# A change to a kernel

A Trainium2 kernel in raw Bass. Each change is traced through the code before it is run; then its result is given, and at the end why.

## The kernel

This version passes the check below. Parts that the changes do not touch are left out, as marked.

~~~python
from contextlib import ExitStack
import concourse.bass as bass
from concourse import mybir
ALU = mybir.AluOpType
ACT = mybir.ActivationFunctionType
F32 = mybir.dt.float32
F32R = mybir.dt.float32r
U32 = mybir.dt.uint32
AX_X = mybir.AxisListType.X
P = 128
HALF = 512
CHUNK = 32
LN_EPS, RMS_EPS = 1e-5, 1e-6
XN_MAX = 60000.0
# ... lines 15 to 21 stand in the diff
    "dve": {"stats": 0, "normalise": 9, "widen": 10, "split_z": 22, "route": 15, "coef": 26,
            "split_w1": 24, "bias": 31, "scale_w2": 31},
    "pool": {"rstd": 2},
# ... lines 25 to 33 stand in the diff
    "pool": {"rms": 30, "affine": 31},
    "sp": {"store": 8},
}
def macaron_kernel(nc, x, wpack, gate_w, proj, vecs, rope, out):
    B, N, D = x.shape
    E = gate_w.shape[1]
    F = (wpack.shape[2] - 1) // (2 + 1 / P)
    F = int(round(F))
    FT = F // P
    NT = N // P
# ... lines 44 to 46 left out
    PASSES = 2 * B
# ... lines 48 to 52 left out
    assert D == P and N == 2 * HALF and PACK == 2 * F + FT + 1
    H = vecs.shape[1] - 4 - 3
    DH = D // H
    with ExitStack() as ctx:
        def sb(name, shape, dt=F32):
            return ctx.enter_context(nc.sbuf_tensor(name, shape, dt))
        def sem(name):
            return ctx.enter_context(nc.semaphore(name))
        hid_ps = ctx.enter_context(nc.psum_tensor("hid_ps", [P, 2, N], F32))
        y_ps = ctx.enter_context(nc.psum_tensor("y_ps", [P, N], F32))
        aux_ps = ctx.enter_context(nc.psum_tensor("aux_ps", [P, N], F32))
        xt = sb("xt", [P, B, NT, D])
        ident = sb("ident", [P, P])
# ... lines 66 to 72 stand in the diff
        rope_sb = sb("rope_sb", [P, 2, N])
        head_eye = sb("head_eye", [P, DH])
        mix_sb = sb("mix_sb", [P, H, DH])
        in_chunk = sb("in_chunk", [P, N])
        cum_cap = sb("cum_cap", [P, NCH])
        w_sb = sb("w_sb", [P, 2, TOP, PACK])
        f_stat = sb("f_stat", [P, NT, 6])
# ... lines 80 to 82 left out
        f_tok = sb("f_tok", [P, NT, D])
# ... lines 84 to 101 left out
        m_var = sb("m_var", [P, 2, NT])
        m_inv = sb("m_inv", [P, 2, NT])
        m_gain = sb("m_gain", [P, NT])
        m_shift = sb("m_shift", [P, NT])
        m_tok = sb("m_tok", [P, NT, D])
        PAD = 3
        xs = sb("xs", [P, PAD + N])
# ... lines 109 to 115 stand in the diff
        alpha = sb("alpha", [P, N])
        small = sb("small", [P, 2, NCH])
        small_e = sb("small_e", [P, 2, NCH])
        cumd = sb("cumd", [P, NCH])
        ncd = sb("ncd", [P, NCH])
        carry = sb("carry", [P, NCH])
        carry_p = sb("carry_p", [P, NCH])
        va = sb("va", [P, N])
        vb = sb("vb", [P, N])
        u = sb("u", [P, N])
        state = sb("state", [P, N])
        gated = sb("gated", [P, N])
# ... lines 128 to 131 left out
        x_in = [sem(f"x_in{b}") for b in range(B)]
        x_in_tail = sem("x_in_tail")
        proj_in, rope_in, small_in, vecs_in = sem("proj_in"), sem("rope_in"), sem("small_in"), sem("vecs_in")
        w1_head_in, w1_head_hi, w1_head_lo = sem("w1_head_in"), sem("w1_head_hi"), sem("w1_head_lo")
        w1_in = [[sem(f"w1_in{i}_{k}") for k in range(TOP)] for i in range(2)]
        w2_in = [sem(f"w2_in{i}") for i in range(2)]
        out_done = sem("out_done")
        made_ident, made_const, made_proj, made_mix = (
            sem("made_ident"), sem("made_const"), sem("made_proj"), sem("made_mix"))
        f_stats_step, f_aggr_done = sem("f_stats_step"), sem("f_aggr_done")
        f_var_eps, f_rstd_done, f_norm_done = sem("f_var_eps"), sem("f_rstd_done"), sem("f_norm_done")
        f_rstd_head, zwide_up = sem("f_rstd_head"), sem("zwide_up")
        f_turned, zt_ready, zwide_ready = sem("f_turned"), sem("zt_ready"), sem("zwide_ready")
        logits_up, logits_read, top_ready = sem("logits_up"), sem("logits_read"), sem("top_ready")
        index_ready, diff_ready, tanh_ready, coef_ready = (
            sem("index_ready"), sem("diff_ready"), sem("tanh_ready"), sem("coef_ready"))
        zhi_ready, zlo_ready = sem("zhi_ready"), sem("zlo_ready")
        w1_hi_ready, w1_lo_ready = sem("w1_hi_ready"), sem("w1_lo_ready")
        w2_hi_ready, w2_lo_ready = sem("w2_hi_ready"), sem("w2_lo_ready")
        hid_hi_ready, hid_lo_ready = sem("hid_hi_ready"), sem("hid_lo_ready")
        bias2a_ready, bias2_ready, w2_scaled = sem("bias2a_ready"), sem("bias2_ready"), sem("w2_scaled")
        hid_up, hid_ready, hid_used = sem("hid_up"), sem("hid_ready"), sem("hid_used")
        yt_ready, y_turned, x_updated = sem("yt_ready"), sem("y_turned"), sem("x_updated")
        m_stats_step, m_aggr_done, m_pool_step = sem("m_stats_step"), sem("m_aggr_done"), sem("m_pool_step")
        m_affine_ready, m_norm_done, x_plus_h = sem("m_affine_ready"), sem("m_norm_done"), sem("x_plus_h")
        m_turned, xs_ready, xs_clipped, conv_step = (
            sem("m_turned"), sem("xs_ready"), sem("xs_clipped"), sem("conv_step"))
        silu_tanh, silu_done = sem("silu_tanh"), sem("silu_done")
        silu_hi_done, silu_lo_done, proj_hi_ready = sem("silu_hi_done"), sem("silu_lo_done"), sem("proj_hi_ready")
        dt_up, dt_exp, dt_ln, dt_done = sem("dt_up"), sem("dt_exp"), sem("dt_ln"), sem("dt_done")
        decay_sum, decay_done, dstep_done, first_done = (
# ... lines 163 to 170 stand in the diff
            sem("gate_up"), sem("gate_tanh"), sem("heads_up"), sem("gated_done"), sem("out_up"), sem("x_mixed"))
# ... lines 172 to 178 stand in the diff
            return sum(by_parts(s) for s in range(slot + 1))
# ... lines 180 to 189 stand in the diff
            if offset_by_parts is None:
                offset_by_parts = offset
            return [s for s in range(PASSES * SLOTS)
                    if tick == TICKS * s + (offset_by_parts if by_parts(s) else offset)]
        def split_at(tick, offset):
            return [s for s in slot_at(tick, offset) if by_parts(s)]
        block = ctx.enter_context(nc.Block())
        @block.sync
        def _(sp):
            def load_x(b):
                sp.dma_start(xt[:, b, :, :], x[b].rearrange("(t p) d -> p t d", p=P)).then_inc(x_in[b], 16)
            def load_experts(q):
# ... lines 202 to 206 left out
                for k in range(TOP):
                    e = sp.value_load(top_i[0:1, k:k + 1], min_val=0, max_val=E - 1)
                    src.append(wpack[bass.ds(e, 1), :, :].rearrange("e p n -> p (e n)"))
# ... lines 210 to 222 left out
            for tick in range(LAST):
                for q in after_pass(tick, AFTER["sp"]["store"]):
                    if q >= B:
                        for i, tiles in enumerate(parts_of(q, NT)):
                            sp.wait_ge(x_updated, 2 * q + (2 if q < PASSES - 1 else 1 + i))
                            sp.dma_start(out[q - B].rearrange("(t p) d -> p t d", p=P)[:, tiles, :],
                                         xt[:, q - B, tiles, :]).then_inc(out_done, 16)
                for q in before_pass(tick, BEFORE["sp"]["load"]):
                    load_experts(q)
            sp.wait_ge(out_done, 16 * (B + 1))
        @block.gpsimd
        def _(pool):
            nc.gpsimd.memset(ident[:, :], 0.0).then_inc(made_ident, 1)
            pool.wait_ge(made_ident, 1)
            nc.gpsimd.affine_select(out=ident[:, :], in_=ident[:, :], compare_op=ALU.not_equal, fill=1.0,
# ... lines 238 to 244 left out
            pool.dma_start(proj_sb[:, :, :], proj.rearrange("p (k n) -> p k n", n=P)).then_inc(proj_in, 16)
            pool.dma_start(rope_sb[:, :, :], rope.rearrange("k p n -> p k n")).then_inc(rope_in, 16)
            def rstd_of(q, tiles, step, done):
                nc.gpsimd.tensor_scalar(f_ve[:, tiles], f_mv[:, tiles, 1], LN_EPS, None, ALU.add).then_inc(f_var_eps, 1)
                pool.wait_ge(f_var_eps, step)
                nc.gpsimd.tensor_tensor(f_rstd[:, tiles], f_ve[:, tiles], neg_half[:, 0, tiles],
                                        ALU.pow).then_inc(done, 1)
            def pass_rstd(q):
                if q == 0:
                    pool.wait_ge(f_aggr_done, NT // 2)
                    rstd_of(q, slice(0, NT // 2), 1, f_rstd_head)
                    pool.wait_ge(f_aggr_done, NT)
                    rstd_of(q, slice(NT // 2, NT), 2, f_rstd_done)
                else:
                    pool.wait_ge(f_aggr_done, NT * (q + 1))
                    pool.wait_ge(f_norm_done, NT * q)
                    rstd_of(q, slice(0, NT), q + 2, f_rstd_done)
            def mixer_rms(b):
                pool.wait_ge(m_aggr_done, NT * (b + 1))
                nc.gpsimd.tensor_scalar(m_var[:, 0, :], m_mv[:, :, 1], LN_EPS, None, ALU.add).then_inc(m_pool_step, 1)
                nc.gpsimd.tensor_scalar(m_var[:, 1, :], m_mv[:, :, 1], 1.0 + RMS_EPS, LN_EPS * RMS_EPS,
                                        ALU.mult, ALU.add).then_inc(m_pool_step, 1)
# ... lines 267 to 271 left out
            def mixer_affine(b):
# ... lines 273 to 276 left out
                nc.gpsimd.tensor_tensor(m_shift[:, :], m_mv[:, :, 0], m_inv[:, 0, :],
                                        ALU.mult).then_inc(m_pool_step, 1)
                pool.wait_ge(m_pool_step, POOL_STEPS * b + 4)
                nc.gpsimd.tensor_scalar(m_shift[:, :], m_shift[:, :], -1.0, None,
                                        ALU.mult).then_inc(m_affine_ready, 1)
# ... lines 282 to 287 left out
            before, after = BEFORE["pool"], AFTER["pool"]
            for tick in range(LAST):
                for q in before_pass(tick, before["rstd"], 2):
                    pass_rstd(q)
                for b in mixer_at(tick, after["rms"]):
                    mixer_rms(b)
                for b in mixer_at(tick, after["affine"]):
                    mixer_affine(b)
        @block.scalar
        def _(act):
            def turn_z(q):
# ... lines 299 to 302 left out
                nc.scalar.activation(f_feat, aux_ps[:, :], ACT.Copy, accum_out=zsum[:, :]).then_inc(zt_ready, 1)
                act.wait_ge(zt_ready, q + 1)
                if q >= 2:
                    act.wait_ge(hid_up, SLOTS * (q - 1))
                nc.scalar.activation(z_hi[:, q % 2, :], f_feat, ACT.Copy).then_inc(zhi_ready, 1)
            def read_logits(q):
# ... lines 309 to 311 left out
                logits = aux_ps[:, 0:E] if q else y_ps[:, HALF:HALF + E]
                nc.scalar.activation(logit[:, :], logits, ACT.Copy).then_inc(logits_read, 1)
# ... lines 314 to 316 left out
            def split_w1(q):
                if q >= 2:
                    act.wait_ge(hid_up, SLOTS * (q - 1))
                for k in range(TOP):
                    head = P if q == 0 and k == 0 else 0
                    if head:
                        act.wait_ge(w1_head_in, 16)
                        nc.scalar.activation(w1_hi[:, 0, 0, 0:head], w_sb[:, 0, 0, 0:head],
                                             ACT.Copy).then_inc(w1_head_hi, 1)
                    act.wait_ge(w1_in[q % 2][k], 16 * (q // 2 + 1))
                    nc.scalar.activation(w1_hi[:, q % 2, k, head:], w_sb[:, q % 2, k, head:F],
                                         ACT.Copy).then_inc(w1_hi_ready, 1)
            def gelu(slot):
                q, t = divmod(slot, SLOTS)
# ... lines 331 to 333 left out
                k, f = divmod(t, FT)
# ... lines 335 to 337 left out
            def split_hid(slot):
# ... lines 339 to 341 left out
                nc.scalar.activation(hid_hi[:, slot % 2, :], hid[:, slot % HBUF, :],
                                     ACT.Copy).then_inc(hid_hi_ready, 1)
            def split_w2(q):
# ... lines 345 to 349 left out
                for k in range(TOP if n else 0):
                    nc.scalar.activation(w2_hi[:, q % 2, k, 0:n], w_sb[:, q % 2, k, W2_AT:W2_AT + n], ACT.Copy,
                                         scale=coef[:, q % 2, k:k + 1]).then_inc(w2_hi_ready, 1)
            def pass_out(q):
# ... lines 354 to 356 left out
                for i, cols in enumerate(parts_of(q, N)):
                    act.wait_ge(hid_used, SLOTS * (q + 1) + i)
                    nc.scalar.activation(yt[:, cols], y_ps[:, cols], ACT.Identity,
                                         bias=bias2[:, q % 2, :]).then_inc(yt_ready, 1)
            def mixer_scale(b):
# ... lines 362 to 364 left out
                nc.scalar.activation(xs[:, PAD:], aux_ps[:, :], ACT.Copy, scale=norm_scale).then_inc(xs_ready, 1)
# ... lines 366 to 382 left out
            def mixer_silu_hi(b):
                act.wait_ge(silu_done, b + 1)
                if b:
                    act.wait_ge(gate_up, b)
                nc.scalar.activation(silu_hi[:, :], silu[:, :], ACT.Copy).then_inc(silu_hi_done, 1)
            def mixer_dt(b):
                nc.scalar.preload_act_table_set("natural_log_exp_and_others")
                act.wait_ge(dt_up, b + 1)
                if b:
                    act.wait_ge(u_ready, b)
                nc.scalar.activation(dt_t[:, :], aux_ps[:, :], ACT.Exp, bias=dt_bias).then_inc(dt_exp, 1)
# ... lines 394 to 399 stand in the diff
                if b:
                    act.wait_ge(final_done, b)
                nc.scalar.activation(alpha[:, :], dstep[:, :], ACT.Exp).then_inc(alpha_exp, 1)
                act.wait_ge(first_done, b + 1)
                act.wait_ge(small_done, b + 1)
                nc.scalar.activation(small_e[:, :, :], small[:, :, :], ACT.Exp).then_inc(small_exp, 1)
                nc.scalar.preload_act_table_set("gelu_and_others")
            def mixer_gate(b):
                act.wait_ge(gate_up, b + 1)
                if b:
                    act.wait_ge(out_up, 2 * b)
                nc.scalar.activation(gated[:, :], aux_ps[:, :], ACT.Tanh, scale=0.5).then_inc(gate_tanh, 1)
# ... lines 412 to 420 left out
            act.wait_ge(made_const, 6)
            before, after = BEFORE["act"], AFTER["act"]
            for tick in range(LAST):
                for slot in slot_at(tick, 0):
                    gelu(slot)
                if tick == 1:
# ... lines 427 to 433 stand in the diff
                    mixer_silu(b)
                for q in after_pass(tick, after["out"]):
                    pass_out(q)
                for q in before_pass(tick, before["turn"]):
                    turn_z(q)
                for q in before_pass(tick, before["logits"]):
                    read_logits(q)
                for q in before_pass(tick, before["tanh"]):
                    top_tanh(q)
                for q in before_pass(tick, before["split_w1"]):
                    split_w1(q)
                for q in before_pass(tick, before["split_w2"]):
                    split_w2(q)
                for b in mixer_at(tick, after["scale"]):
                    mixer_scale(b)
                for b in mixer_at(tick, after["residual"]):
                    mixer_residual(b)
                for b in mixer_at(tick, after["tap"]):
                    mixer_tap(b)
                for b in mixer_at(tick, after["silu_hi"]):
# ... lines 454 to 459 stand in the diff
                    mixer_gate(b)
        @block.tensor
        def _(pe):
            def up(slot):
                q, t = divmod(slot, SLOTS)
                k, f = divmod(t, FT)
# ... lines 466 to 473 left out
                rows = slice(f * P, (f + 1) * P)
                hi, lo = w1_hi[:, q % 2, k, rows], w1_lo[:, q % 2, k, rows]
                for w, z, first, end in ((hi, z_hi, True, False), (hi, z_lo, False, False), (lo, z_hi, False, True)):
                    if t == 0 and z is z_lo:
                        pe.wait_ge(zlo_ready, q + 1)
                    if slot == 0 and w is lo:
                        pe.wait_ge(w1_head_lo, 1)
                    elif (slot == 1 or f == 0) and w is lo:
                        pe.wait_ge(w1_lo_ready, TOP * q + k + 1)
                    for h in range(2):
                        cols = slice(h * HALF, (h + 1) * HALF)
                        last = nc.tensor.matmul(hid_ps[:, slot % 2, cols], w, z[:, q % 2, cols],
                                                start=first, stop=end)
                last.then_inc(hid_up, 1)
            def down(slot):
                q, t = divmod(slot, SLOTS)
                k, f = divmod(t, FT)
# ... lines 491 to 496 left out
                if by_parts(slot):
                    rows = slice(f * P, (f + 1) * P)
                    hi, lo = w2_hi[:, q % 2, k, rows], w2_lo[:, q % 2, k, rows]
                    h_hi, h_lo = hid_hi[:, slot % 2, :], hid_lo[:, slot % 2, :]
                    terms = [(hi, h_hi, hid_hi_ready), (lo, h_hi, None), (hi, h_lo, hid_lo_ready)]
# ... lines 502 to 505 left out
                for i, (wt, src, ready) in enumerate(terms):
                    if ready:
                        pe.wait_ge(ready, split_slots(slot))
                    for half in range(2):
                        cols = slice(half * HALF, (half + 1) * HALF)
                        end = i == len(terms) - 1
                        last = nc.tensor.matmul(y_ps[:, cols], wt, src[:, cols], start=t == 0 and i == 0,
                                                stop=t == SLOTS - 1 and end)
# ... lines 514 to 526 stand in the diff
                    if t % (NT // 2) == 0:
                        free(t // (NT // 2))
                    pe.wait_ge(tile_ready, before + t + 1)
# ... lines 530 to 546 stand in the diff
                    if q == PASSES - 1:
                        pe.wait_ge(yt_ready, q + 1 + half)
                    for t in range(half * NT // 2, (half + 1) * NT // 2):
                        cols = slice(t * P, (t + 1) * P)
# ... lines 551 to 557 stand in the diff
                    pe.wait_ge(silu_hi_done, b + 1)
                    if b == 0:
                        pe.wait_ge(made_proj, 3)
                for half in range(2):
                    free(half)
                    cols = slice(half * HALF, (half + 1) * HALF)
                    for wt, z, first, end in ((proj_hi, silu_hi, True, False), (proj_lo, silu_hi, False, False),
                                              (proj_hi, silu_lo, False, True)):
                        if w == 0 and half == 0 and z is silu_lo:
                            pe.wait_ge(silu_lo_done, b + 1)
                        last = nc.tensor.matmul(aux_ps[:, cols], wt[:, w, :], z[:, cols], start=first, stop=end)
# ... lines 569 to 599 stand in the diff
            for t in range(NT):
                pe.wait_ge(f_norm_done, t + 1)
                last = nc.tensor.matmul(y_ps[:, 0:P], f_tok[:, t, :], ones[:, :], start=t == 0, stop=t == NT - 1)
            last.then_inc(zwide_up, 1)
            pe.wait_ge(small_in, 16)
            pe.wait_ge(zwide_ready, 1)
            nc.tensor.matmul(y_ps[:, HALF:HALF + E], zsum_wide[:, :], gate_sb[:, :],
# ... lines 607 to 611 left out
            before, after = BEFORE["pe"], AFTER["pe"]
            for tick in range(LAST):
                for slot in slot_at(tick, 0):
                    up(slot)
                for slot in slot_at(tick, SLOT["down"], SLOT["down_parts"]):
                    down(slot)
                for q in after_pass(tick, after["turn_y"]):
                    post(q)
                for q in before_pass(tick, before["norm"]):
                    pre_norm(q)
                for q in before_pass(tick, before["route"]):
                    pre_route(q)
                for b in mixer_at(tick, after["norm"]):
                    mixer_norm(b)
                for b in mixer_at(tick, after["dt"]):
# ... lines 627 to 634 stand in the diff
                    mixer_heads(b)
                for b in mixer_at(tick, after["out"]):
                    mixer_out(b)
        @block.vector
        def _(dve):
            V = nc.vector
            def pass_stats(q):
                b = q % B
                if q < B:
                    dve.wait_ge(x_in[b], 16)
                else:
                    dve.wait_ge(x_mixed, 2 * (b + 1))
# ... lines 647 to 656 left out
            def pass_normalise(q):
# ... lines 658 to 661 left out
                for t in range(NT):
# ... lines 663 to 666 left out
                    V.tensor_scalar(f_tok[:, t, :], xt[:, q % B, t, :], f_mv[:, t, 0:1], f_rstd[:, t:t + 1],
                                    ALU.subtract, ALU.mult).then_inc(f_norm_done, 1)
# ... lines 669 to 687 left out
            def widen_sum(q):
                dve.wait_ge(zt_ready, q + 1)
                if q:
                    dve.wait_ge(logits_up, q)
                V.tensor_scalar(zsum_wide[:, :], ones[:, :], zsum[:, 0:1], None, ALU.mult).then_inc(zwide_ready, 1)
            def route(q):
                dve.wait_ge(logits_read, q + 1)
# ... lines 695 to 702 left out
            def coefficients(q):
                dve.wait_ge(tanh_ready, q + 1)
                for k in range(TOP):
                    V.tensor_scalar(coef[:, q % 2, k:k + 1], top_t[:, :], 0.25 if k == 0 else -0.25, 0.25,
                                    ALU.mult, ALU.add).then_inc(coef_ready, 1)
            def scale_w2(q):
# ... lines 709 to 711 left out
                for k in range(TOP):
                    if n:
                        dve.wait_ge(w2_hi_ready, TOP * sum(split_of(p) > 0 for p in range(q)) + k + 1)
                        V.scalar_tensor_tensor(w2_lo[:, q % 2, k, 0:n], w_sb[:, q % 2, k, W2_AT:W2_AT + n],
                                               coef[:, q % 2, k:k + 1], w2_hi[:, q % 2, k, 0:n].bitcast(F32),
                                               ALU.mult, ALU.subtract).then_inc(w2_lo_ready, 1)
                    if n < F:
                        w2 = w_sb[:, q % 2, k, W2_AT + n:W2_AT + F]
                        V.tensor_scalar(w2, w2, coef[:, q % 2, k:k + 1], None, ALU.mult).then_inc(w2_scaled, 1)
# ... lines 721 to 726 left out
            def out_bias(q):
# ... lines 728 to 730 left out
                V.tensor_scalar(bias2a[:, :], b2[0], coef[:, q % 2, 0:1], None, ALU.mult).then_inc(bias2a_ready, 1)
                dve.wait_ge(bias2a_ready, q + 1)
                V.scalar_tensor_tensor(bias2[:, q % 2, :], b2[1], coef[:, q % 2, 1:2], bias2a[:, :],
                                       ALU.mult, ALU.add).then_inc(bias2_ready, 1)
            def update_x(q):
                xb = xt[:, q % B, :, :].rearrange("p t d -> p (t d)")
                for half in range(2):
                    cols = slice(half * HALF, (half + 1) * HALF)
                    dve.wait_ge(y_turned, 2 * q + 1 + half)
                    V.tensor_tensor(xb[:, cols], aux_ps[:, cols], xb[:, cols], ALU.add).then_inc(x_updated, 1)
            def mixer_stats(b):
                dve.wait_ge(x_updated, 2 * (b + 1))
# ... lines 743 to 749 left out
            def mixer_normalise(b):
# ... lines 751 to 754 left out
                for t in range(NT):
                    V.tensor_scalar(m_tok[:, t, :], xt[:, b, t, :], m_mv[:, t, 0:1], m_inv[:, 1, t:t + 1],
                                    ALU.subtract, ALU.mult).then_inc(m_norm_done, 1)
            def mixer_clip(b):
                dve.wait_ge(xs_ready, b + 1)
                V.tensor_scalar(xs[:, PAD:], xs[:, PAD:], XN_MAX, -XN_MAX, ALU.min, ALU.max).then_inc(xs_clipped, 1)
            def mixer_conv(b, k):
                dve.wait_ge(conv_step, 4 * b + k)
                V.scalar_tensor_tensor(xc[:, :], xs[:, k:k + N], conv_w[:, k:k + 1], xc[:, :],
                                       ALU.mult, ALU.add).then_inc(conv_step, 1)
            def mixer_silu(b):
                dve.wait_ge(silu_tanh, b + 1)
                V.scalar_tensor_tensor(silu[:, :], silu[:, :], 1.0, xc[:, :],
                                       ALU.add, ALU.mult).then_inc(silu_done, 1)
            def mixer_silu_lo(b):
                dve.wait_ge(silu_hi_done, b + 1)
                if b:
                    dve.wait_ge(gate_up, b)
                V.tensor_tensor(silu_lo[:, :], silu[:, :], silu_hi[:, :].bitcast(F32),
                                ALU.subtract).then_inc(silu_lo_done, 1)
            def mixer_decay(b):
# ... lines 776 to 778 left out
                V.tensor_tensor_scan(decay[:, :], in_chunk[:, :], dt_t[:, :], 0.0,
                                     ALU.mult, ALU.add).then_inc(decay_sum, 1)
# ... lines 781 to 787 left out
            def mixer_carry_decay(b):
# ... lines 789 to 791 left out
                V.tensor_scalar(small[:, 0, :], first_of(decay), -1.0, None, ALU.mult).then_inc(first_done, 1)
                V.tensor_tensor_scan(cumd[:, :], last_of(decay), cum_cap[:, :], 0.0,
                                     ALU.add, ALU.min).then_inc(cumd_done, 1)
                dve.wait_ge(cumd_done, b + 1)
                V.tensor_scalar(ncd[:, :], cumd[:, :], cumd[:, 0:1], DECAY_MAX,
                                ALU.subtract, ALU.min).then_inc(ncd_done, 1)
                dve.wait_ge(ncd_done, b + 1)
# ... lines 799 to 805 stand in the diff
                dve.wait_ge(v_rot, b + 1)
                V.tensor_tensor(u[:, :], va[:, :], dt_t[:, :], ALU.mult).then_inc(u_ready, 1)
            def mixer_cos(b):
                for half in range(2):
                    cols = slice(half * HALF, (half + 1) * HALF)
                    dve.wait_ge(v_up, 2 * b + 1 + half)
# ... lines 812 to 822 stand in the diff
                dve.wait_ge(alpha_done, b + 1)
                dve.wait_ge(u_ready, b + 1)
                if b:
                    dve.wait_ge(heads_up, 2 * b)
                V.tensor_tensor_scan(state[:, :], alpha[:, :], u[:, :], 0.0, ALU.mult, ALU.add).then_inc(local_done, 1)
            def mixer_scan2(b):
                dve.wait_ge(local_done, b + 1)
                dve.wait_ge(small_exp, b + 1)
                V.tensor_tensor_scan(carry[:, 1:NCH], last_of(state)[:, 0:NCH - 1], small_e[:, 1, 1:NCH], 0.0,
                                     ALU.add, ALU.mult).then_inc(carry_done, 1)
                dve.wait_ge(carry_done, b + 1)
                V.tensor_tensor(carry_p[:, 1:NCH], carry[:, 1:NCH], small_e[:, 0, 1:NCH],
                                ALU.mult).then_inc(carry_scaled, 1)
# ... lines 836 to 839 left out
                V.tensor_tensor_scan(state[:, :], alpha[:, :], u[:, :], 0.0, ALU.mult, ALU.add).then_inc(final_done, 1)
            def mixer_gated(b):
                dve.wait_ge(gate_tanh, b + 1)
                for half in range(2):
                    cols = slice(half * HALF, (half + 1) * HALF)
                    dve.wait_ge(heads_up, 2 * b + 1 + half)
                    V.scalar_tensor_tensor(gated[:, cols], gated[:, cols], 1.0, aux_ps[:, cols],
                                           ALU.add, ALU.mult).then_inc(gated_done, 1)
            def mixer_add(b):
                dve.wait_ge(x_plus_h, NT * (b + 1))
                xb = xt[:, b, :, :].rearrange("p t d -> p (t d)")
                for half in range(2):
                    cols = slice(half * HALF, (half + 1) * HALF)
                    dve.wait_ge(out_up, 2 * b + 1 + half)
                    V.tensor_tensor(xb[:, cols], aux_ps[:, cols], xb[:, cols], ALU.add).then_inc(x_mixed, 1)
# ... lines 855 to 867 stand in the diff
            dve.wait_ge(zwide_up, 1)
            V.tensor_copy(zsum_wide[:, :], y_ps[:, 0:P]).then_inc(zwide_ready, 1)
            route(0)
            pass_stats(1)
            split_z(0)
            coefficients(0)
            dve.wait_ge(proj_in, 16)
            flat = proj_sb[:, :, :].rearrange("p k n -> p (k n)")
            V.tensor_scalar(flat, flat, 0.5, None, ALU.mult).then_inc(made_proj, 1)
# ... lines 877 to 881 left out
            before, after = BEFORE["dve"], AFTER["dve"]
            for tick in range(LAST):
                for slot in split_at(tick, SLOT["lo"]):
# ... lines 885 to 888 left out
                for q in before_pass(tick, before["stats"], 2):
                    pass_stats(q)
                for q in before_pass(tick, before["normalise"], 2):
                    pass_normalise(q)
                for q in after_pass(tick, after["update"]):
                    update_x(q)
                for b in mixer_at(tick, after["stats"]):
                    mixer_stats(b)
                for q in before_pass(tick, before["widen"]):
                    widen_sum(q)
                for q in before_pass(tick, before["split_z"]):
                    split_z(q)
                for q in before_pass(tick, before["route"]):
                    route(q)
                for q in before_pass(tick, before["coef"]):
                    coefficients(q)
                for q in before_pass(tick, before["split_w1"]):
                    split_w1(q)
                for q in before_pass(tick, before["scale_w2"]):
                    scale_w2(q)
                for q in before_pass(tick, before["bias"]):
                    out_bias(q)
                for b in mixer_at(tick, after["normalise"]):
                    mixer_normalise(b)
                for b in mixer_at(tick, after["clip"]):
                    mixer_clip(b)
                for k in range(1, 4):
                    for b in mixer_at(tick, after[f"conv{k}"]):
                        mixer_conv(b, k)
                for b in mixer_at(tick, after["silu"]):
                    mixer_silu(b)
                for b in mixer_at(tick, after["silu_lo"]):
                    mixer_silu_lo(b)
                for b in mixer_at(tick, after["cos"]):
                    mixer_cos(b)
                for b in mixer_at(tick, after["sin"]):
                    mixer_sin(b)
                for b in mixer_at(tick, after["decay"]):
                    mixer_decay(b)
                for b in mixer_at(tick, after["dstep"]):
                    mixer_dstep(b)
                for b in mixer_at(tick, after["carry"]):
                    mixer_carry_decay(b)
                for b in mixer_at(tick, after["u"]):
                    mixer_input(b)
                for b in mixer_at(tick, after["u2"]):
                    mixer_times_dt(b)
                for b in mixer_at(tick, after["scan"]):
                    mixer_scan(b)
                for b in mixer_at(tick, after["scan2"]):
                    mixer_scan2(b)
                for b in mixer_at(tick, after["gated"]):
                    mixer_gated(b)
                for b in mixer_at(tick, after["add"]):
                    mixer_add(b)
def kernel(L0_attn_x, L0_attn_norm_scale, L0_attn_conv_w, L0_attn_conv_b, L0_attn_in_proj_w, L0_attn_dt_bias,
           L0_attn_head_mix, L0_attn_out_proj_w, L0_ffn_gate_w, L0_ffn_w1, L0_ffn_b1, L0_ffn_w2, L0_ffn_b2):
    import numpy as np
    import concourse.bacc as bacc
    from concourse.bass_utils import run_bass_kernel_spmd
    def arr(a):
        return np.ascontiguousarray(np.asarray(a))
    x = arr(L0_attn_x)
    B, N, D = x.shape
    H = L0_attn_head_mix.shape[0]
    dh = D // H
    E, _, F = L0_ffn_w1.shape
    ft = F // D
    w2 = arr(L0_ffn_w2).reshape(E, ft, D, D).transpose(0, 2, 1, 3).reshape(E, D, F)
# ... lines 958 to 974 stand in the diff
    nc = bacc.Bacc("TRN2", target_bir_lowering=False, num_devices=1)
    aps = []
    for name in list(ins):
        a = ins[name] = np.ascontiguousarray(ins[name])
        aps.append(nc.dram_tensor(name, a.shape, mb.dt.from_np(a.dtype), kind="ExternalInput").ap())
    res = nc.dram_tensor("out_dram", x.shape, mb.dt.float32, kind="ExternalOutput").ap()
# ... lines 981 to 983 left out
~~~

## The check

Each version is built for the chip and then run in the instruction-level simulator with its race detector on. The run must end, and the outputs must be finite and agree with the reference within bounds. A version can fail by a data race, a semaphore race, a deadlock, NaN or inf, wrong values, a read of memory that it has not written, or a refusal by the build. The simulator fills memory that was never written with NaN and refuses most reads of bytes that still belong to an earlier tile. The race detector takes semaphore waits and drains, with what follows from them, as order. Queue order serves between TensorE's matmuls and transposes, except in the row-tile case below; on another engine it does not order a compute instruction's write after an earlier compute instruction's read, whatever the distance. It also counts as data races, when nothing orders them, two engines on one PSUM bank and 32-partition quadrant, reads included; two matmuls from different row tiles of one tiling mode into one bank and quadrant; and two Pool instructions in which different Q7 cores both read or both write the same 16 partitions, the cores being counted from each operand's start partition. A wait on an engine's compute instruction covers its earlier compute instructions. Most reads of SBUF or PSUM bytes last written under another tensor's name are refused, padding included.

## Change 1, to the kernel above

~~~diff
--- before.py
+++ after.py
@@ -15,7 +15,10 @@
 DT_MIN, DT_MAX = 0.001, 2.0
 DECAY_MAX, CUM_DECAY_MAX = 20.0, 80.0
 TICKS = 4
-SLOT = {"down": 7, "down_parts": 9, "hi": 1, "lo": 6, "parts": 0, "parts_alone": 3, "parts_first": 2}
+SLOT = {"down": 7, "down_parts": 9, "hi": 1, "lo": 6}
+PARTS = {0: 2, 1: 0, 2: 0, 3: 0, 4: 0, 5: 3, 6: 3, 7: 3}
+HOLD = {0: 0, 1: 0, 2: 0, 3: 0}
+LATE = {2: 0, 3: 0, 4: 0, 5: 0, 6: 0, 7: 0}
 BEFORE = {
     "pe": {"norm": 10, "route": 14},
     "act": {"turn": 8, "tanh": 24, "split_w1": 20, "split_w2": 28, "logits": 9},
@@ -25,9 +28,9 @@
     "sp": {"load": 15},
 }
 AFTER = {
-    "pe": {"turn_y": 4, "norm": 16, "dt": 31, "v": 32, "vs": 35, "gate": 51, "heads": 59, "out": 60},
+    "pe": {"turn_y": 4, "norm": 16, "dt": 31, "v": 32, "gate": 51, "heads": 59, "out": 60},
     "act": {"out": 2, "scale": 16, "silu": 21, "dt": 30, "decay": 37, "gate": 51, "silu_hi": 25, "residual": 20,
-            "tap": 16},
+            "tap": 16, "swap": 33},
     "dve": {"update": 8, "stats": 10, "normalise": 13, "silu": 25, "cos": 32, "sin": 37, "decay": 32,
             "carry": 37, "u": 42, "scan": 46, "gated": 57, "add": 62, "silu_lo": 27, "clip": 19,
             "conv1": 22, "conv2": 22, "conv3": 22, "dstep": 37, "u2": 42, "scan2": 53},
@@ -66,7 +69,7 @@
         ones = sb("ones", [P, P])
         neg_half = sb("neg_half", [P, 2, NT])
         gate_sb = sb("gate_sb", [P, E])
-        proj_sb = sb("proj_sb", [P, 5, P])
+        proj_sb = sb("proj_sb", [P, 4, P])
         vec_sb = sb("vec_sb", [P, 7 + H])
         conv_w, conv_b = vec_sb[:, 0:4], vec_sb[:, 4:5]
         dt_bias, norm_scale, mix_col = vec_sb[:, 5:6], vec_sb[:, 6:7], vec_sb[:, 7:7 + H]
@@ -109,7 +112,7 @@
         xc = sb("xc", [P, N])
         silu = sb("silu", [P, N])
         silu_hi, silu_lo = sb("silu_hi", [P, N], F32R), sb("silu_lo", [P, N], F32R)
-        proj_hi, proj_lo = sb("proj_hi", [P, 4, P], F32R), sb("proj_lo", [P, 4, P], F32R)
+        proj_hi, proj_lo = sb("proj_hi", [P, 3, P], F32R), sb("proj_lo", [P, 3, P], F32R)
         dt_t = sb("dt_t", [P, N])
         decay = sb("decay", [P, N])
         dstep = sb("dstep", [P, N])
@@ -163,8 +166,8 @@
             sem("decay_sum"), sem("decay_done"), sem("dstep_done"), sem("first_done"))
         cumd_done, ncd_done, small_done = sem("cumd_done"), sem("ncd_done"), sem("small_done")
         alpha_exp, small_exp, alpha_done = sem("alpha_exp"), sem("small_exp"), sem("alpha_done")
-        v_up, v_cos, vs_up, v_sin, v_rot, u_ready = (
-            sem("v_up"), sem("v_cos"), sem("vs_up"), sem("v_sin"), sem("v_rot"), sem("u_ready"))
+        v_up, v_cos, v_swapped, v_sin, v_rot, u_ready = (
+            sem("v_up"), sem("v_cos"), sem("v_swapped"), sem("v_sin"), sem("v_rot"), sem("u_ready"))
         local_done, carry_done, carry_scaled, u_seeded, final_done = (
             sem("local_done"), sem("carry_done"), sem("carry_scaled"), sem("u_seeded"), sem("final_done"))
         gate_up, gate_tanh, heads_up, gated_done, out_up, x_mixed = (
@@ -172,7 +175,7 @@
         PERIOD = TICKS * SLOTS
         LAST = PASSES * PERIOD + max(AFTER[e][k] for e, k in (("pe", "turn_y"), ("dve", "update"), ("sp", "store"))) + 1
         def split_of(q):
-            return SLOT["parts_first"] if q == 0 else SLOT["parts_alone"] if q > B else SLOT["parts"]
+            return PARTS[q]
         def by_parts(slot):
             return slot % FT < split_of(slot // SLOTS)
         def split_slots(slot):
@@ -180,10 +183,9 @@
         def after_pass(tick, offset):
             return [q for q in range(PASSES) if tick == PERIOD * (q + 1) + offset]
         def mixer_at(tick, offset):
-            return [b for b in after_pass(tick, offset) if b < B]
+            return [b for b in range(B) if tick == PERIOD * (b + 1) + offset + HOLD[b]]
         def before_pass(tick, offset, first=1):
-            q, r = divmod(tick - offset, PERIOD)
-            return [q + 1] if r == 0 and first <= q + 1 < PASSES else []
+            return [q for q in range(first, PASSES) if tick == PERIOD * (q - 1) + offset + LATE.get(q, 0)]
         def parts_of(q, n):
             return [slice(0, n)] if q < PASSES - 1 else [slice(0, n // 2), slice(n // 2, n)]
         def slot_at(tick, offset, offset_by_parts=None):
@@ -394,6 +396,12 @@
                 act.wait_ge(dt_exp, b + 1)
                 nc.scalar.activation(dt_t[:, :], dt_t[:, :], ACT.Ln, bias=1.0).then_inc(dt_ln, 1)
                 nc.scalar.preload_act_table_set("gelu_and_others")
+            def mixer_swap(b):
+                act.wait_ge(v_up, 2 * (b + 1))
+                if b:
+                    act.wait_ge(v_rot, b)
+                for to, of in ((slice(0, P // 2), slice(P // 2, P)), (slice(P // 2, P), slice(0, P // 2))):
+                    nc.scalar.activation(vb[to, :], aux_ps[of, :], ACT.Copy).then_inc(v_swapped, 1)
             def mixer_decay(b):
                 nc.scalar.preload_act_table_set("natural_log_exp_and_others")
                 act.wait_ge(dstep_done, b + 1)
@@ -427,7 +435,7 @@
                     split_w2(0)
                 if tick == 3 * TICKS:
                     act.wait_ge(made_proj, 1)
-                    nc.scalar.activation(proj_hi[:, :, :], proj_sb[:, 0:4, :], ACT.Copy).then_inc(proj_hi_ready, 1)
+                    nc.scalar.activation(proj_hi[:, :, :], proj_sb[:, 0:3, :], ACT.Copy).then_inc(proj_hi_ready, 1)
                 for slot in split_at(tick, SLOT["hi"]):
                     split_hid(slot)
                 for b in mixer_at(tick, after["silu"]):
@@ -454,6 +462,8 @@
                     mixer_silu_hi(b)
                 for b in mixer_at(tick, after["dt"]):
                     mixer_dt(b)
+                for b in mixer_at(tick, after["swap"]):
+                    mixer_swap(b)
                 for b in mixer_at(tick, after["decay"]):
                     mixer_decay(b)
                 for b in mixer_at(tick, after["gate"]):
@@ -514,13 +524,14 @@
                         if slot == PASSES * SLOTS - 1 and end and half == 0:
                             last.then_inc(hid_used, 1)
                 last.then_inc(hid_used, 1)
-            last_reader = []
-            def take_aux(*reader):
-                before = last_reader.pop() if last_reader else None
-                last_reader.append(reader)
+            aux_busy = []
+            def take_aux(*drained):
+                before = aux_busy.pop() if aux_busy else ()
+                aux_busy.append(drained)
                 def free(half):
-                    if before and (half == 0 or before[2] > before[1]):
-                        pe.wait_ge(before[0], before[1 + half])
+                    for done, first_half, both in before:
+                        if half == 0 or both > first_half:
+                            pe.wait_ge(done, both if half else first_half)
                 return free
             def turn(tiles, free, tile_ready, before):
                 for t in range(NT):
@@ -530,17 +541,17 @@
                     last = nc.tensor.transpose(aux_ps[:, t * P:(t + 1) * P], tiles(t), ident[:, :])
                 return last
             def pre_norm(q):
-                free = take_aux(zt_ready, q + 1, q + 1)
+                free = take_aux((zt_ready, q + 1, q + 1))
                 turn(lambda t: f_tok[:, t, :], free, f_norm_done, NT * q).then_inc(f_turned, 1)
             def pre_route(q):
                 pe.wait_ge(zwide_ready, q + 1)
-                free = take_aux(logits_read, q + 1, q + 1)
+                free = take_aux((logits_read, q + 1, q + 1))
                 free(0)
                 free(1)
                 nc.tensor.matmul(aux_ps[:, 0:E], zsum_wide[:, :], gate_sb[:, :],
                                  start=True, stop=True).then_inc(logits_up, 1)
             def post(q):
-                free = take_aux(x_updated, 2 * q + 1, 2 * q + 2)
+                free = take_aux((x_updated, 2 * q + 1, 2 * q + 2))
                 pe.wait_ge(yt_ready, q + 1)
                 for half in range(2):
                     free(half)
@@ -551,7 +562,7 @@
                         last = nc.tensor.transpose(aux_ps[:, cols], yt[:, cols], ident[:, :])
                     last.then_inc(y_turned, 1)
             def mixer_norm(b):
-                free = take_aux(xs_ready, b + 1, b + 1)
+                free = take_aux((xs_ready, b + 1, b + 1))
                 turn(lambda t: m_tok[:, t, :], free, m_norm_done, NT * b).then_inc(m_turned, 1)
             def project_silu(b, w, free, done, by_half):
                 if w == 0:
@@ -569,31 +580,29 @@
                     if by_half or half == 1:
                         last.then_inc(done, 1)
             def mixer_dt(b):
-                project_silu(b, 0, take_aux(dt_exp, b + 1, b + 1), dt_up, False)
+                project_silu(b, 0, take_aux((dt_exp, b + 1, b + 1)), dt_up, False)
             def mixer_v(b):
-                project_silu(b, 1, take_aux(v_cos, 2 * b + 1, 2 * b + 2), v_up, True)
-            def mixer_vs(b):
-                project_silu(b, 2, take_aux(v_sin, 2 * b + 1, 2 * b + 2), vs_up, True)
+                project_silu(b, 1, take_aux((v_cos, 2 * b + 1, 2 * b + 2), (v_swapped, 2 * b + 2, 2 * b + 2)), v_up, True)
             def mixer_gate(b):
-                project_silu(b, 3, take_aux(gate_tanh, b + 1, b + 1), gate_up, False)
+                project_silu(b, 2, take_aux((gate_tanh, b + 1, b + 1)), gate_up, False)
             def mixer_heads(b):
                 pe.wait_ge(final_done, b + 1)
                 if b == 0:
                     pe.wait_ge(made_mix, 1)
-                free = take_aux(gated_done, 2 * b + 1, 2 * b + 2)
+                free = take_aux((gated_done, 2 * b + 1, 2 * b + 2))
                 for half in range(2):
                     free(half)
                     cols = slice(half * HALF, (half + 1) * HALF)
                     nc.tensor.matmul(aux_ps[:, cols], mix_sb[:, :, :].rearrange("p m d -> p (m d)"),
                                      state[:, cols], start=True, stop=True).then_inc(heads_up, 1)
             def mixer_out(b):
-                free = take_aux(x_mixed, 2 * b + 1, 2 * b + 2)
+                free = take_aux((x_mixed, 2 * b + 1, 2 * b + 2))
                 for half in range(2):
                     free(half)
                     pe.wait_ge(gated_done, 2 * b + 1 + half)
                     for t in range(half * NT // 2, (half + 1) * NT // 2):
                         cols = slice(t * P, (t + 1) * P)
-                        last = nc.tensor.matmul(aux_ps[:, cols], gated[:, cols], proj_sb[:, 4, :],
+                        last = nc.tensor.matmul(aux_ps[:, cols], gated[:, cols], proj_sb[:, 3, :],
                                                 start=True, stop=True)
                     last.then_inc(out_up, 1)
             pe.wait_ge(made_const, 2)
@@ -627,8 +636,6 @@
                     mixer_dt(b)
                 for b in mixer_at(tick, after["v"]):
                     mixer_v(b)
-                for b in mixer_at(tick, after["vs"]):
-                    mixer_vs(b)
                 for b in mixer_at(tick, after["gate"]):
                     mixer_gate(b)
                 for b in mixer_at(tick, after["heads"]):
@@ -799,7 +806,7 @@
                 V.tensor_tensor(small[:, 1, 1:NCH], ncd[:, 0:NCH - 1], ncd[:, 1:NCH],
                                 ALU.subtract).then_inc(small_done, 1)
             def mixer_input(b):
-                dve.wait_ge(v_sin, 2 * (b + 1))
+                dve.wait_ge(v_sin, b + 1)
                 V.tensor_tensor(va[:, :], va[:, :], vb[:, :], ALU.add).then_inc(v_rot, 1)
             def mixer_times_dt(b):
                 dve.wait_ge(dt_done, b + 1)
@@ -812,11 +819,8 @@
                     V.tensor_tensor(va[:, cols], aux_ps[:, cols], rope_sb[:, 0, cols],
                                     ALU.mult).then_inc(v_cos, 1)
             def mixer_sin(b):
-                for half in range(2):
-                    cols = slice(half * HALF, (half + 1) * HALF)
-                    dve.wait_ge(vs_up, 2 * b + 1 + half)
-                    V.tensor_tensor(vb[:, cols], aux_ps[:, cols], rope_sb[:, 1, cols],
-                                    ALU.mult).then_inc(v_sin, 1)
+                dve.wait_ge(v_swapped, 2 * (b + 1))
+                V.tensor_tensor(vb[:, :], vb[:, :], rope_sb[:, 1, :], ALU.mult).then_inc(v_sin, 1)
             def mixer_scan(b):
                 dve.wait_ge(alpha_exp, b + 1)
                 V.memset(first_of(alpha), 0.0).then_inc(alpha_done, 1)
@@ -855,13 +859,14 @@
             def mixer_constants():
                 dve.wait_ge(made_ident, 2)
                 dve.wait_ge(vecs_in, 16)
-                V.tensor_reduce(head_eye[:, :], ident[:, :].rearrange("p (h d) -> p d h", d=DH), AX_X,
+                V.tensor_reduce(head_eye[:, :].rearrange("p (a j) -> p a j", a=2),
+                                ident[:, :].rearrange("p (a h j) -> p a j h", a=2, h=H), AX_X,
                                 ALU.add).then_inc(made_proj, 1)
                 dve.wait_ge(made_proj, 2)
                 V.tensor_tensor(mix_sb[:, :, :], head_eye[:, :].unsqueeze(1).broadcast_to([P, H, DH]),
                                 mix_col.unsqueeze(2).broadcast_to([P, H, DH]), ALU.mult).then_inc(made_mix, 1)
                 dve.wait_ge(proj_hi_ready, 1)
-                V.tensor_tensor(proj_lo[:, :, :], proj_sb[:, 0:4, :], proj_hi[:, :, :].bitcast(F32),
+                V.tensor_tensor(proj_lo[:, :, :], proj_sb[:, 0:3, :], proj_hi[:, :, :].bitcast(F32),
                                 ALU.subtract).then_inc(made_proj, 1)
             pass_stats(0)
             pass_normalise(0)
@@ -958,17 +963,18 @@
     b1 = arr(L0_ffn_b1).reshape(E, ft, D).transpose(0, 2, 1)
     b2 = arr(L0_ffn_b2)[:, :, None]
     wpack = np.concatenate([arr(L0_ffn_w1), b1, w2, b2], axis=2)
+    halves = np.arange(D).reshape(H, 2, dh // 2).transpose(1, 0, 2).reshape(D)
     win = arr(L0_attn_in_proj_w)
-    swapped = win[:, D:2 * D].reshape(D, H, 2, dh // 2)[:, :, ::-1, :].reshape(D, D)
-    proj = np.concatenate([win[:, :2 * D], swapped, win[:, 2 * D:], arr(L0_attn_out_proj_w)], axis=1)
+    proj = np.concatenate([win[:, :D][:, halves], win[:, D:2 * D][:, halves], win[:, 2 * D:],
+                           arr(L0_attn_out_proj_w)], axis=1)
     vecs = np.concatenate([arr(L0_attn_conv_w).reshape(D, -1), arr(L0_attn_conv_b)[:, None],
-                           arr(L0_attn_dt_bias)[:, None], arr(L0_attn_norm_scale)[:, None],
-                           np.repeat(arr(L0_attn_head_mix), dh, axis=0)], axis=1)
+                           arr(L0_attn_dt_bias)[halves][:, None], arr(L0_attn_norm_scale)[:, None],
+                           np.repeat(arr(L0_attn_head_mix), dh, axis=0)[halves]], axis=1)
     inv = (1.0 / np.float32(10000.0) ** (np.arange(0, dh, 2, dtype=np.float32) / np.float32(dh))).astype(np.float32)
     ang = (np.arange(N, dtype=np.float32)[None, :] * inv[:, None]).astype(np.float32).astype(np.float64)
     cos, sin = np.cos(ang), np.sin(ang)
-    rope = np.stack([np.tile(np.concatenate([cos, cos]), (H, 1)),
-                     np.tile(np.concatenate([-sin, sin]), (H, 1))]).astype(np.float32)
+    rope = np.stack([np.tile(np.concatenate([cos, cos]), (H, 1))[halves],
+                     np.tile(np.concatenate([-sin, sin]), (H, 1))[halves]]).astype(np.float32)
     ins = {"x_dram": x, "wpack_dram": wpack, "gate_w_dram": arr(L0_ffn_gate_w), "proj_dram": proj,
            "vecs_dram": vecs, "rope_dram": rope}
     from concourse import mybir as mb
~~~

### Trace

1. Hunks in order.
- Tables: `PARTS`, `HOLD`, `LATE` replace the `parts*` keys; `"vs": 35` leaves the PE table; `"swap": 33` joins the ACT table.
- `proj_sb` shrinks from 5 to 4 blocks, `proj_hi`/`proj_lo` from 4 to 3.
- Semaphore `vs_up` becomes `v_swapped`.
- `split_of`, `mixer_at`, `before_pass` read the new tables.
- New ACT `mixer_swap`: reads `aux_ps`, writes `vb`, waits on `v_up` and `v_rot`, increments `v_swapped`.
- The `proj_hi` copy uses `0:3`.
- `take_aux` accepts several readers; callers wrap their triples.
- `mixer_v` lists `v_cos` and `v_swapped`; `mixer_vs` goes; gate uses block 2, out uses block 3.
- DVE: `mixer_input` waits `v_sin >= b+1`; `mixer_sin` works in place on `vb`; `head_eye` gets a new rearrangement; `proj_lo` uses `0:3`.
- Host: permutation `halves` on the dt and v columns, `dt_bias`, `head_mix` rows and `rope` rows.

2. Schedule tables. B is not printed; keys 0..7 and 0..3 fit B = 4, PASSES = 8. The old rule gave 2 for q = 0, 3 for q > 4, else 0, which equals `PARTS`. The old `mixer_at` fired at `PERIOD*(b+1)+offset`, the new one likewise with `HOLD` = 0. The old `before_pass` returned q+1 at `tick = PERIOD*q + offset`, which is `PERIOD*(q'-1)+offset` for q' = q+1. The ticks are unchanged.

3. Block indices. `proj` now holds dt, v, gate, out: 4 blocks of 128 columns, matching `[P, 4, P]`. Before, `win[:, 2*D:]` filled exactly one block of five, so it is D wide. dt is 0, v is 1, gate is 2, out is 3, as the PE lines use them. `proj_hi[:, :, :]` and `proj_sb[:, 0:3, :]` both have 384 columns. SBUF use only falls.

4. `take_aux`. For one triple (s, a, c): half 0 waits s ≥ a; half 1 waits s ≥ c only if c > a. That is the old behaviour. The user after `mixer_v(b)` waits `v_cos >= 2b+1` and `v_swapped >= 2b+2` at half 0, and `v_cos >= 2b+2` at half 1. For b = 0 these are 1, 2, 2; for b = 3 they are 7, 8, 8. Both readers are done before PE overwrites `aux_ps`.

5. Counts. `mixer_swap` increments twice per b; `mixer_sin` waits 2(b+1): 2, 4, 8 for b = 0, 1, 3. `v_sin` now rises once per b and `mixer_input` waits b+1. The removed `mixer_vs` took with it the wait on `v_cos` (now passed to the next user, step 4) and the `v_sin` wait for `aux_ps`, which `mixer_sin` no longer reads. Each of these semaphores has a single incrementing engine.

6. Can the swap deadlock? ACT at offset 33 needs `v_up`, from PE offset 32, which needs `dt_exp` from ACT offset 30, earlier in the ACT stream. `v_rot >= b` comes from the previous mixer's DVE offset 42. DVE offset 37 needs `v_swapped`, which needs nothing from DVE past offset 27 of this mixer. Every new wait points to an earlier tick and, by the chains just traced, the printed lines form no cycle.

7. `vb` hazards. ACT writes `vb` for mixer b after `act.wait_ge(v_rot, b)`, and `v_rot` is incremented by the add that reads `vb` in mixer b−1, itself behind `v_sin`. For b = 0 the swap is the first writer and covers partitions 0..63 and 64..127, all N columns. `mixer_sin` reads after both copies. This closes.

8. Operand legality of the swap. Input `aux_ps[64:128, :]` to output `vb[0:64, :]`, then the reverse: ScalarE may read PSUM and write SBUF, fp32, 1024 columns, starts at 0 and 64. On differing start partitions of input and output for ScalarE the Trainium skill does not say; this stays open as a build risk.

9. Who else reads `aux_ps` while the swap does? `aux_ps` is `[P, 1024]` fp32, 4 KiB per partition: columns 0..511 in one bank, 512..1023 in the next. After `mixer_v(b)` both of these read it:
- DVE offset 32: `dve.wait_ge(v_up, 2 * b + 1 + half)`, then `V.tensor_tensor(va[:, cols], aux_ps[:, cols], rope_sb[:, 0, cols], ALU.mult).then_inc(v_cos, 1)`, over all 128 partitions of one bank per half.
- ACT offset 33: `act.wait_ge(v_up, 2 * (b + 1))`, then reads of `aux_ps[64:128, :]` and `aux_ps[0:64, :]`, both banks.

For b = 0, DVE half 1 is released by `v_up >= 2` and reads the second bank, quadrants 0..3. ACT's first copy is released by the same `v_up >= 2` and reads both banks, quadrants 2 and 3. `mixer_swap` has no wait on `v_cos`; its second wait is skipped for b = 0 and for later b refers to the previous mixer. `mixer_cos` has no wait on `v_swapped`.

10. Does an indirect chain order them? ACT would have to wait, between `mixer_dt` (offset 30) and the swap (33), on something that follows `v_cos`. A DVE instruction after `mixer_cos` that ACT waits on at ticks up to 33: `mixer_decay` on ACT waits `dstep_done` but sits at offset 37, after the swap. With PERIOD a multiple of 4, offset 32 carries a `gelu`, whose waits (lines 331 to 333) are left out; it precedes PE's tick-32 `mixer_v` only loosely and can reach DVE work through PE solely for instructions issued by tick 32. PE's `up` and `down` at tick 32 stand before `mixer_v` in its queue, and `mixer_cos` depends on `mixer_v`, so they cannot follow `v_cos`. `split_hid` at offset 33 occurs only for slots by parts, and `PARTS[2]`, which governs the slot there in mixer 0, is 0. In the other direction, `mixer_cos` stands on DVE before any wait on `v_swapped`. The printed lines leave the two reads unordered. The Trainium skill, "PSUM — Partial Sum Buffer", states that a ScalarE read and a VectorE read of one bank and quadrant collide even though neither writes, and the check counts that pairing as a data race.

11. Values. New row i = a·64 + h·(dh/2) + j holds old feature h·dh + a·dh/2 + j. Swapping partitions 0..63 with 64..127 flips a, the old within-head swap, and `rope` is permuted alike. `head_eye[p, (a j)]` sums `ident` over h of columns (a h j), giving 1 at the within-head index of p; times the permuted `mix_col` the heads output returns in the original order, matching the unpermuted gate. The convolution and norm vectors act before the projection and stay unpermuted. The arithmetic holds.

12. Weighing. Counts, indices and values close. The partition-shifting copy might be refused, but no printed rule says so. The unordered ACT and DVE reads of the `aux_ps` banks in steps 9 and 10 lack an ordering on every schedule and arise at mixer 0. The forecast is a data race, a PSUM bank conflict between `mixer_swap` and `mixer_cos`.

Verdict before the run: it fails with a data race (chance of passing: 6 in 100).

### Result

The version failed with a data race.

~~~text
PsumBankConflict: PSUM bank conflict (core 0): Activation READ(aux_ps) and the earlier DVE READ(aux_ps) both use PSUM bank 6, partitions 64-95, and nothing orders them: the earlier instruction is DVE instruction #171 and engine Activation is only synchronized with DVE instructions through #150.
Prior Instruction I-2771 : DVE TensorTensor wait:S[v_up]>=1 out=[dt.float32@va_set:[[1024, 128], [1, 512]]] in=[dt.float32@aux_ps_set:[[1024, 128], [1, 512]], dt.float32@rope_sb_set:[[2048, 128], [1, 512]]] op=AluOpType.mult  update:S[v_cos]++1
Current Instruction I-652 : ACT Activation wait:S[v_up]>=2 out=[dt.float32@vb_set:[[1024, 64], [1, 1024]]] in=[dt.float32@aux_ps_set+65536:[[1024, 64], [1, 1024]], 0, 1, 0] func=ActivationFunctionType.Copy  update:S[v_swapped]++1
~~~

## Trying a fix

Steps 9 and 10 found it: I-2771 is the half-0 `mixer_cos` read (`v_up` >= 1), I-652 the first `mixer_swap` copy (`v_up` >= 2), both on bank 6, partitions 64-95. `mixer_swap` must wait for both `v_cos` increments; delaying `mixer_cos` instead would also serve.

~~~diff
--- before.py
+++ after.py
@@ -399,4 +399,5 @@
             def mixer_swap(b):
                 act.wait_ge(v_up, 2 * (b + 1))
+                act.wait_ge(v_cos, 2 * (b + 1))
                 if b:
                     act.wait_ge(v_rot, b)
~~~

`mixer_cos` raises `v_cos` twice per mixer, so the count 2(b+1) puts both DVE reads before both ACT copies. The next `v_cos` increments follow a later `mixer_v`, which stands behind PE's wait on `v_swapped`, so the count cannot race. DVE reaches `mixer_cos` at offset 32 before any wait on the swap, so the printed lines form no cycle. A left-out wait or a hidden value fault is the remaining risk, and a small one. Chance of passing: 90 in 100.

The patched version passed the check.

The run confirms that no PSUM conflict is left in the simulator (not run on a chip). The patch cures the fault: both `mixer_cos` reads end before either copy starts. Each copy reads both banks, so it shares a bank and quadrants with each of the two `mixer_cos` reads, and the wait must count both. The `v_up` wait in `mixer_swap` is now implied by `v_cos`, as is the `v_cos` triple in `mixer_v` by `v_swapped`; both are harmless.

## Why change 1 failed

The rule comes from the check and from the Trainium skill, "PSUM — Partial Sum Buffer": two engines on one bank and quadrant collide, read against read included. A common wait on the producing matmul orders neither reader after the other. Before the change DVE was the sole reader of that result, so `mixer_cos` needed only `v_up`.

By that page a chip would raise `PSUM_COLLISION` and colliding reads mostly return wrong data, whenever the two overlap in time.

The trace in hindsight. The forecast was right. Step 9 decided it by setting the two waits on `v_up` side by side, and step 10 found no chain between the engines; both findings hold. Step 10 speaks of a `down` at tick 32, but `SLOT` puts `down` at 7 or 9 past a multiple of 4, an odd tick, so only `up` is issued there, which changes nothing. Step 9 worked through DVE half 1 and the second bank; the message names half 0, which the step also covers, since the copy reads both banks. The doubt of step 8 is settled for the build and simulator: the partition-shifting copy was accepted. The patched version keeps the permutation and passes, which agrees with step 11. Step 2 inferred B = 4 from table keys, and step 10 rested partly on the left-out waits of `gelu`.

To carry over. When a change adds an access to PSUM on a second engine, a read beside a read included, check that waits or drains, directly or through a chain, order the two accesses wherever they share a bank and 32-partition quadrant; two readers that both wait on the producing matmul are not ordered by that.
